# A change to a kernel

A Trainium2 kernel in raw Bass. Each change is traced through the code before it is run; then its result is given, and at the end why.

## The inputs

From the reference program:

~~~python
kernel_name = 'mk_sandwich_d1_jaxref_r4_6f48b5'
~~~

The reference program's inputs, by name, type and shape:

~~~text
L0_attn_x: float32 [4, 1024, 256]
L0_attn_w1: float32 [256, 256]
L0_attn_w2: float32 [256, 256]
L0_attn_w3: float32 [256, 256]
L0_attn_conv_w: float32 [256, 1, 3]
L0_attn_conv_b: float32 [256]
L0_attn_A_w: float32 [512, 256]
L0_attn_A_b: float32 [512]
L0_attn_B_w: float32 [512, 256]
L0_attn_B_b: float32 [512]
L0_attn_C_w: float32 [256, 512]
L0_attn_C_b: float32 [256]
L0_attn_D_w: float32 [256, 256]
L0_attn_D_b: float32 [256]
L0_attn_dl_w: float32 [512, 256]
L0_attn_dl_b: float32 [512]
L0_ffn_ln_gamma: float32 [256]
L0_ffn_ln_beta: float32 [256]
L0_ffn_router_w: float32 [256, 8]
L0_ffn_gate_up_w: float32 [8, 256, 2048]
L0_ffn_down_w: float32 [8, 1024, 256]
L0_ffn_shared_gate_up_w: float32 [256, 512]
L0_ffn_shared_down_w: float32 [256, 256]
~~~

## The kernel

This version passes the check below. Parts that the changes do not touch are left out, as marked.

~~~python
import concourse.bass as bass
from concourse import mybir
from contextlib import ExitStack
F32 = mybir.dt.float32
F32R = mybir.dt.float32r
I32 = mybir.dt.int32
ALU = mybir.AluOpType
ACT = mybir.ActivationFunctionType
AX = mybir.AxisListType
P = 128
B, L, D, H = 4, 1024, 256, 512
E, F, FS, K = 8, 1024, 256, 2
T = B * L
DC, HC, FC, SC = D // P, H // P, F // P, FS // P
HALF = 512
HT = HALF // P
LT = L // P
TT = T // P
EPS = 1e-5
CLIP = 10.0
LINEAR = 16.0
DL_AT, A_AT, B_AT = 0, DC * H, DC * 2 * H
C_AT = DC * 3 * H
DD_AT = C_AT + HC * D
W_COLS = DD_AT + DC * D
W1_AT, W2_AT, W3_AT = 0, DC * D, 2 * DC * D
RT_AT = 3 * DC * D
F_COLS = RT_AT + DC * E
SGU_AT, SDN_AT = 0, DC * 2 * FS
S_COLS = SDN_AT + SC * D
V_CW, V_CB = 0, 3 * DC
V_AB = V_CB + DC
V_BB, V_DLB = V_AB + HC, V_AB + 2 * HC
V_CDB = V_DLB + HC
V_G, V_BE = V_CDB + 2 * DC, V_CDB + 3 * DC
V_COLS = V_BE + DC
G = 256
GT = G // P
NS = E + 1
NP = ((T * K + E * (P - 1)) // P - NS) // GT
SLOTS = NP + NS
LEAD, BODY, REPEATS = 5, 4, 8
CW = 4 * P + D
MAXG = T // G + 1
CAP = T + G
ROW = D + 4
ID, CODE, SECOND, MORE = D, D + 1, D + 2, D + 3
SPARE = E * CAP
WB = E * FC // B
# ... lines 50 to 58 stand in the diff
    with ExitStack() as ctx:
        def sb(name, shape, dt=F32):
            return ctx.enter_context(nc.sbuf_tensor(name, shape, dt))
        def sem(name):
            return ctx.enter_context(nc.semaphore(name))
        w_both = sb("w_both", [P, 2 * W_COLS + HALF // 8], F32R)
        xs_hi = sb("xs_hi", [P, DC, L], F32R)
        xs_lo = sb("xs_lo", [P, DC, L], F32R)
        h_hi = [sb(f"h_hi{i}", [P, HC, HALF], F32R) for i in range(2)]
        h_lo = [sb(f"h_lo{i}", [P, HC, HALF], F32R) for i in range(2)]
        x_in = sb("x_in", [P, LT, D])
        u = sb("u", [P, DC, L + 2])
        cv = sb("cv", [P, DC, L])
        delta = sb("delta", [P, 2, HALF])
        decay = sb("decay", [P, 2, HALF])
        a_cum = sb("a_cum", [P, HALF])
        bx = sb("bx", [P, HALF])
        h = sb("h", [P, 2, HALF])
        carry_a = sb("carry_a", [P, HC])
        carry_h = sb("carry_h", [P, HC])
        s = sb("s", [P, DC, HALF])
        g = sb("g", [P, DC, HALF])
        xr = sb("xr", [P, HT, D])
        xnt = sb("xnt", [P, XS, DC, HALF])
        w_sh = sb("w_sh", [P, S_COLS])
        n2 = sb("n2", [P, 2, HT, ROW])
        cdb = sb("cdb", [P, DC])
        knee = sb("knee", [P, HC])
        linear = sb("linear", [P, 1])
        st = sb("st", [P, LT, 6])
        mv = sb("mv", [P, LT, 2])
        ve = sb("ve", [P, LT])
        rs = sb("rs", [P, LT])
        nm = sb("nm", [P, LT])
        st2 = sb("st2", [P, 2 * HT, 6])
        mv2 = sb("mv2", [P, 2 * HT, 2])
        ve2 = sb("ve2", [P, HT])
        rs2 = sb("rs2", [P, HT])
        nm2 = sb("nm2", [P, HT])
        ve4 = sb("ve4", [P, HT])
        rs4 = sb("rs4", [P, HT])
        nm4 = sb("nm4", [P, HT])
        top = sb("top", [P, LT])
        prob = sb("prob", [P, LT, E])
        total = sb("total", [P, LT])
        pick = [sb(f"pick{k}", [P, LT, E]) for k in range(K)]
        val = [sb(f"val{k}", [P, LT]) for k in range(K)]
        desc = sb("desc", [P, LT, E])
        score = sb("score", [P, LT, E])
        best = sb("best", [P, LT])
        both_flat = sb("both", [P, E * LT])
        run_flat = sb("run_sum", [P, E * LT])
        count = sb("count", [P, E])
        offset = sb("offset", [P, E])
# ... lines 113 to 120 stand in the diff
        start_row, limits, number = tables
        star = sb("star", [P, 3], I32)
        star_f, star_top, star_code, star_groups = [sb(f"star_{i}", [P, 1]) for i in ("f", "top", "code", "groups")]
        star_mask = sb("star_mask", [P, E])
        end_row = sb("end_row", [P, E], I32)
        n_all, pairs, kept, groups = [sb(name, [P, E]) for name in ("n_all", "pairs", "kept", "groups")]
        singles, single_end, single_start, single_base = [sb(f"single_{name}", [P, E]) for name in ("count", "end", "start", "base")]
        group_end = sb("group_end", [P, E + 1])
        past, passed = [decay[:, 0, i * 256:i * 256 + NP * E].rearrange("p (g e) -> p g e", e=E) for i in range(2)]
        over = decay[:, 1, 0:E * MAXG].rearrange("p (e j) -> p e j", e=E)
        unused, expert_f, passed_f, row_f, starred = [decay[:, 1, (4 + i) * 48:(4 + i) * 48 + NP] for i in range(5)]
        steady, fresh = [decay[:, 1, (9 + i) * 48:(9 + i) * 48 + NS] for i in range(2)]
        single_ring = [nc.alloc_sbuf_tensor_at(f"single_ring{at}", [P, places, PLACE if places > 1 else W_ROW], F32R, offset=at)
                       for at, places in ((XNT_AT, 5), (H_AT, 2), (FULL_AT, 1))]
        banks = [ctx.enter_context(nc.psum_tensor(f"bank{i}", [P, HALF], F32)) for i in range(8)]
        w_raw_loaded = [sem(f"w_raw_loaded{i}") for i in range(len(weights))]
        vec_loaded = sem("vec_loaded")
        w_full_loaded = [sem(f"w_full_loaded{i}") for i in range(len(full))]
        w_hi_ready, w_lo_ready = sem("w_hi_ready"), sem("w_lo_ready")
        pad_set, consts_made = sem("pad_set"), sem("consts_made")
        steps, ends_ready, ends_cleared = sem("plan_steps"), sem("ends_ready"), sem("ends_cleared")
        x_loaded = [sem(f"x_loaded{i}") for i in range(2)]
        xr_loaded = sem("xr_loaded")
        x1_stored = sem("x1_stored")
        scattered = [sem(f"scattered{i}") for i in range(2)]
        meta_done = sem("meta_done")
        w_sh_loaded = sem("w_sh_loaded")
        sg_done, su_done, sd_done = sem("sh_gate_done"), sem("sh_up_done"), sem("sh_down_done")
        s_clipped, s_silu, s_hid, s_out = sem("sh_clipped"), sem("sh_silu"), sem("sh_hid"), sem("sh_out")
        s_stored = [[sem(f"sh_stored{i}{f}") for f in range(2)] for i in range(2)]
        stats_seen = sp_seen = pool_seen = sem("mixer_waits_seen")
        cdb_made = sem("cdb_made")
        x_order, a_order, d_order, start_made = sem("x_order"), sem("a_order"), sem("d_order"), sem("start_made")
        a_aggr, d_aggr = sem("a_aggr"), sem("d_aggr")
        root_a, root_d = sem("root_a"), sem("root_d")
        mv_ready, rs_ready, xn_ready = sem("mv_ready"), sem("rs_ready"), sem("xn_ready")
# ... lines 157 to 169 left out
        x1_ready, mv3_ready, rs4_ready, n2_ready = sem("x1_ready"), sem("mv3_ready"), sem("rs4_ready"), sem("n2_ready")
        t2_done, xnt_ready, logits_done = sem("t2_done"), sem("xnt_ready"), sem("logits_done")
        shifted, probs_exp, counted = sem("shifted"), sem("probs_exp"), sem("counted")
        counts_done, route_steps, slots_ready = sem("counts_done"), sem("route_steps"), sem("slots_ready")
        e_raw_loaded = [sem(f"e_raw_loaded{i}") for i in range(WS)]
        e_stored = [sem(f"e_split_stored{i}") for i in range(WS)]
        e_hi_made, e_lo_made = sem("e_hi_made"), sem("e_lo_made")
        before_set, before_made = sem("before_set"), sem("before_made")
        star_steps, star_ready, plan_ready = sem("star_steps"), sem("star_ready"), sem("plan_ready")
        def free(engine, what):
            if what == "x_ps":
                engine.wait_ge(yn_ready, 2 * B + 1)
            elif what == "gu_ps":
                engine.wait_ge(s_hid, 4 * B)
            elif what == "down_ps":
                engine.wait_ge(s_out, 4 * B)
                engine.wait_ge(slots_ready, B + 2)
            elif what == "xg":
                engine.wait_ge(s_done, 4 * B + 2)
                engine.wait_ge(cv_ready, 4 * B + 2)
            elif what == "gate":
                engine.wait_ge(xs_lo_ready, 4 * B)
                engine.wait_ge(plan_ready, 1)
            elif what == "tables":
                engine.wait_ge(plan_ready, 2)
            elif what == "x1":
                engine.wait_ge(x1_stored, 16 + 32 * B)
            elif what == "acc":
                engine.wait_ge(ends_cleared, 16 * (E + 2))
                for i in range(2):
                    for f in range(2):
                        engine.wait_ge(s_stored[i][f], 16 * sum(buf_of(k) == i for k in range(2 * B)))
        flat = lambda v: v.rearrange("p a b -> p (a b)")
        quad = lambda v: v.rearrange("p (a b c) -> p a b c", a=2, b=2)
        xs_flat = [flat(v[:, :, :]) for v in (xs_hi, xs_lo)]
        h_flat = [flat(v[:, :, :]) for v in h_lo]
# ... lines 206 to 218 stand in the diff
                 hg_home, hg_lo_home,
                 quad(cv_flat[:, 4 * G:4 * G + 2 * GT * D]), acc, x1, flat(xr[:, :, :]))
        e_sync, e_gpsimd, e_tensor, e_scalar, e_vector = experts(
            nc, ctx, w_s, xs_dram, acc_dram, x1_dram, out, group_expert, group_change, group_row, group_code, vec, ident, neg_half,
            homes, banks, star, free)
        block = ctx.enter_context(nc.Block())
        raw_w = xnt[:, :, :, :].rearrange("p s c l -> p (s c l)")
        y_n = g[:, :, :].rearrange("p c l -> p (c l)").rearrange("p (t d) -> p t d", d=D)
        LINKS = 17 + 2 * K
        UNITS = [(half, j) for half in range(2) for j in range(HC)]
        NU = len(UNITS)
        ROUTER = (9, 12, 13, 14)
        xt = cv
        counts = banks[5][:, LT * E:(LT + 2) * E]
        hid = [t[:, :, :] for t in (h, delta)]
        sh = [[a_cum[:, :].rearrange("p (t d) -> p t d", d=D), bx[:, :].rearrange("p (t d) -> p t d", d=D)],
              [x_in[:, 0:2, :], x_in[:, 2:4, :]]]
        def round_of(b, half):
            return (b, 0, LT) if b < B - 1 else (b + half, half * HT, HT)
        def hid_of(k):
            return hid[0 if k < B - 1 else k % 2]
        def buf_of(k):
            return 0 if k < B - 1 else k % 2
        def sh_of(k):
            return sh[buf_of(k)]
        def used(k):
            return 16 * sum(buf_of(i) == buf_of(k) for i in range(k))
        ORDER = {
            "sync":
                "x0/1 x1/1 n0/0 n1/0 xr0/0 n2/0 n3/0 n4/0 n5/0 n6/0 n7/0 n8/0 n9/0 n10/0 spare/0 n11/0 n12/0 n13/0 n14/0 n15/0 "
                "st0/0 n0/1 xr1/0 n1/1 sh/0 n2/1 x0/2 n3/1 n4/1 x1/2 n5/1 n6/1 st1/0 n7/1 n8/1 n9/1 n10/1 xr0/1 n11/1 n12/1 n13/1 "
                "x0/3 x1/3 n14/1 st0/1 n15/1 xr1/1 n0/2 sh/1 n1/2 n2/2 n3/2 n4/2 st1/1 n5/2 n6/2 xr0/2 n7/2 n8/2 n9/2 n10/2 n11/2 "
                "n12/2 n13/2 sh/2 st0/2 n14/2 xr1/2 n15/2 n0/3 n1/3 n2/3 n3/3 st1/2 n4/3 n5/3 xr0/3 n6/3 n7/3 n8/3 n9/3 st0/3 n10/3 "
                "xr1/3 n11/3 rw/3 st1/3 n12/3 sh/3 n13/3 n14/3 n15/3 sh/4 sh/5 ww/3 sh/6",
            "tensor":
# ... lines 254 to 265 left out
                "d0.11/3 x0/3 g1/6 d1.7/3 x1/3 d1.8/3 y0/5 d1.9/3 y1/5 g0/7 d1.11/3 g1/7 y0/6 y1/6 y0/7 y1/7",
            "scalar":
# ... lines 268 to 289 left out
                "d1.8/3 s0/6 e0/5 x1/3 s1/6 d1.10/3 e1/5 s0/7 s1/7 e0/6 e1/6 e0/7 e1/7",
            "vector":
# ... lines 292 to 309 left out
                "x0/3 w14/3 clip0/6 w15/3 times0/6 clip1/6 d1.10/3 x1/3 times1/6 d1.11/3 clip0/7 d1.12/3 clip1/7 times0/7 times1/7",
            "gpsimd":
                "m0/0 m1/0 m0/1 lo0/0 lo1/0 lo2/0 lo3/0 tab/0 lo4/0 m1/1 lo5/0 d0.5/0 lo6/0 lo7/0 d0.6/0 d1.5/0 d1.6/0 lo0/1 lo1/1 "
                "lo2/1 lo3/1 m0/2 m1/2 lo4/1 lo5/1 d0.5/1 lo6/1 lo7/1 d0.12/0 d0.13/0 d0.14/0 d0.15/0 d0.6/1 d1.5/1 d1.12/0 d1.13/0 "
                "d1.14/0 d1.6/1 d1.15/0 lo0/2 lo1/2 lo2/2 lo3/2 lo4/2 m0/3 lo5/2 m1/3 d0.5/2 lo6/2 lo7/2 d0.12/1 d0.13/1 d0.6/2 "
                "d0.14/1 d0.15/1 d1.12/1 d1.13/1 d1.5/2 d1.14/1 d1.15/1 lo0/3 d1.6/2 lo1/3 lo2/3 lo3/3 lo4/3 d0.5/3 lo5/3 lo6/3 "
                "lo7/3 d0.12/2 d0.13/2 d0.14/2 d0.15/2 d1.12/2 d1.13/2 d0.6/3 d1.14/2 d1.15/2 d1.5/3 d1.6/3 d0.12/3 d0.13/3 d0.14/3 "
                "d0.15/3 d1.12/3 d1.13/3 d1.14/3 d1.15/3",
        }
        def run(name, stages):
            for word in ORDER[name].split():
                stage, b = word.split("/")
                kind = stage.rstrip("0123456789.")
                stages[kind](int(b), *(int(i) for i in stage[len(kind):].split(".") if i))
        def W(hi_lo, at, c, width, lo=0, n=P):
            return hi_lo[:, at + c * width + lo:at + c * width + lo + n]
        @block.sync
        def _(sp):
            rows_of_star, weights_of_star, third_rows, other_groups = e_sync(sp)
            def load_x(b, half):
                sp.dma_start(x_in[:, half * HT:(half + 1) * HT, :], x[b, rows_of(half), :].rearrange("(t p) d -> p t d", p=P)
                             ).then_inc(x_loaded[half], 16)
            def passed(semaphore, value):
                sp.wait_ge(semaphore, value)
                sp.sem_inc(sp_seen, 1)
            def rows_of(half):
                return slice(half * HALF, (half + 1) * HALF)
            def load_xr(b, half):
                k = b * 2 + half
                passed(x1_stored, k * 16 + 16)
                passed(n2_ready, k + 1)
                sp.dma_start(xr[:, :, :], x[b, rows_of(half), :].rearrange("(t p) d -> p t d", p=P)).then_inc(xr_loaded, 16)
            def store_x1(b, half):
                passed(x1_ready, b * 2 + half + 1)
                sp.dma_start(x1_dram[b, rows_of(half), :].rearrange("(t p) d -> p t d", p=P), xr[:, :, :]).then_inc(x1_stored, 16)
            def store_shared(k):
                for f in range(2):
                    rows = slice(k * HALF + f * 2 * P, k * HALF + (f + 1) * 2 * P)
                    sp.wait_ge(s_out, 2 * k + f + 1)
# ... lines 349 to 354 stand in the diff
                ahead = c + WS - 1
                if ahead < B * WB:
                    if c > 0:
                        sp.wait_ge(e_stored[ahead % WS], ahead // WS * 48)
# ... lines 359 to 367 stand in the diff
            spare = pad[:, :, :].rearrange("p m d -> p (m d)")
            load_x(0, 0)
            load_x(0, 1)
            for n in range(2):
                load_weights(raw_w, *weights[n], w_raw_loaded[n])
            load_weights(w_full, *full[0], w_full_loaded[0])
            sp.dma_start(vec[:, :], consts).then_inc(vec_loaded, 16)
            for n in range(2, len(weights)):
                load_weights(raw_w, *weights[n], w_raw_loaded[n])
            for n in range(1, len(full)):
                load_weights(w_full, *full[n], w_full_loaded[n])
            for at, src, chunks in shared:
                sp.dma_start(w_sh[:, at:at + chunks * src.shape[1]].rearrange("p (c n) -> p c n", c=chunks),
                             src.rearrange("(c p) n -> p c n", p=P)).then_inc(w_sh_loaded, 16)
            for n in range(WS - 1):
                load_raw(n)
            def spare_rows(b):
                sp.wait_ge(consts_made, 2)
                sp.dma_start(xs_dram[SPARE:SPARE + G, :].rearrange("(p m) d -> p (m d)", p=P), spare).then_inc(ends_cleared, 16)
                sp.wait_ge(start_made, 1)
                sp.dma_start(acc_dram[T:T + G, :].rearrange("(p m) d -> p (m d)", p=P), zeros[:, 0:GT * D]).then_inc(ends_cleared, 16)
            def next_x(b, half):
                passed(t1_done, (b - 1) * 4 + 2 * half + 2)
                load_x(b, half)
            def first_rows(b):
                sp.wait_ge(star_ready, 1)
                sp.wait_ge(cv_ready, 4 * B + 2)
                for half in range(2):
                    sp.wait_ge(scattered[half], (B - 1) * 16 * HT * K)
                rows_of_star(b)
                rows_of_star(b, 1)
            def first_weights(b):
                sp.wait_ge(s_done, 4 * B + 2)
                for i in range(WS):
                    sp.wait_ge(e_stored[i], 48 * ((B * WB - 1 - i) // WS + 1))
                weights_of_star()
            run("sync", {"rw": first_rows, "ww": first_weights, "spare": spare_rows, "x": next_x, "n": lambda b, n: next_chunk(b, n), "xr": load_xr, "st": store_x1,
                         "sh": store_shared})
            sp.wait_ge(ends_ready, 1)
            for e in range(E):
                row = sp.value_load(end_row[0:1, e:e + 1], min_val=e * CAP, max_val=e * CAP + T)
                sp.dma_start(xs_dram[bass.ds(row, G), :].rearrange("(p m) d -> p (m d)", p=P), spare).then_inc(ends_cleared, 16)
            store_shared(2 * B - 1)
            sp.wait_ge(plan_ready, 1)
            third_rows()
            sp.wait_ge(ends_cleared, 16 * (E + 2))
            for half in range(2):
                sp.wait_ge(scattered[half], B * 16 * HT * K)
            other_groups()
        @block.tensor
        def _(pe):
            first_turn, all_groups = e_tensor(pe)
            def product(out, hi, lo, x_hi, x_lo, first, last):
                nc.tensor.matmul(out, hi, x_hi, start=first, stop=False)
                nc.tensor.matmul(out, hi, x_lo, start=False, stop=False)
                return nc.tensor.matmul(out, lo, x_hi, start=False, stop=last)
            def full(out, w, x, first, last):
                return nc.tensor.matmul(out, w, x, start=first, stop=last)
            def x_turn(b, n):
                half, c = n // 2, n % 2
                if c == 0:
                    pe.wait_ge(xn_ready, 2 * b + half + 1)
                if n == 0:
                    pe.wait_ge(bx_ready, b * NU + 2)
                    if b == 0:
                        pe.wait_ge(consts_made, 1)
                for t in range(HT):
                    i = nc.tensor.transpose(banks[n][:, t * P:(t + 1) * P],
                                            x_in[:, half * HT + t, c * P:(c + 1) * P], ident[:, :])
                i.then_inc(t1_done, 1)
            def u_product(b, n):
                half, o = n // 2, n % 2
                cols = slice(half * HALF, (half + 1) * HALF)
                if b == 0 and n == 0:
# ... lines 442 to 476 left out
            def d_stage(b, half, d):
# ... lines 478 to 521 left out
                if d in (7, 8):
                    c = d - 7
                    if c == 0:
                        pe.wait_ge(n2_ready, k + 2)
                        pe.wait_ge(slots_ready, b + 1 if b < B - 1 else b + half + 1)
# ... lines 527 to 556 left out
            def sh_gate(k, f):
                if f == 0:
                    pe.wait_ge(w_sh_loaded, 32)
                    pe.wait_ge(u_copied, min(k + 2, B) * 4)
                    pe.wait_ge(bx_ready, min(k + 1, B) * NU + 2)
# ... lines 562 to 583 left out
        def _(act):
# ... lines 585 to 591 left out
            def split_high(b, n):
# ... lines 593 to 595 left out
                nc.scalar.activation(w_hi[:, cols], raw_w[:, cols], ACT.Copy).then_inc(w_hi_ready, 1)
# ... lines 597 to 602 left out
            def copy_xt(b, n):
# ... lines 604 to 607 left out
                nc.scalar.activation(xt[:, c, half * HALF:(half + 1) * HALF], banks[n][:, :], ACT.Copy).then_inc(xt_ready, 1)
            def copy_u(b, n):
# ... lines 610 to 613 left out
                nc.scalar.activation(u[:, o, 1 + half * HALF:1 + (half + 1) * HALF], banks[n][:, :], ACT.Copy).then_inc(u_copied, 1)
# ... lines 615 to 627 left out
            def round_xs(b, n):
# ... lines 629 to 632 left out
                nc.scalar.activation(xs_hi[cols], cv[cols], ACT.Copy).then_inc(xs_hi_ready, 1)
# ... lines 634 to 654 left out
            def round_h(b, n):
                half, j = UNITS[n]
                act.wait_ge(h_ready, b * NU + n + 1)
                nc.scalar.activation(h_hi[half][:, j, :], h[:, n % 2, :], ACT.Copy).then_inc(h_hi_ready, 1)
# ... lines 659 to 667 left out
                    nc.scalar.activation(s[:, o, :], banks[6 + o][:, :], ACT.Identity, bias=cdb[:, o:o + 1]).then_inc(s_ready, 1)
                if d in (2, 3):
                    o = d - 2
                    take_table("silu")
                    if o == 0 and k > 0:
                        act.wait_ge(x1_ready, k)
                    act.wait_ge(g_done, 2 * k + o + 1)
                    nc.scalar.activation(g[:, o, :], banks[6 + o][:, :], ACT.Silu).then_inc(g_ready, 1)
                if d == 6:
                    act.wait_ge(rs2_ready, k + 1)
                    for t in range(HT):
                        i = nc.scalar.activation(y_n[:, t, :], banks[6 + t // 2][:, (t % 2) * D:(t % 2 + 1) * D],
                                                 ACT.Identity, bias=nm2[:, t:t + 1], scale=rs2[:, t:t + 1])
                    i.then_inc(yn_ready, 1)
                if d == 16:
                    act.wait_ge(rs4_ready, k + 1)
                    if not (isinstance(k, int) and k < 2):
                        act.wait_ge(scattered[half], k // 2 * 16 * HT * K)
                    for t in range(HT):
                        i = nc.scalar.activation(n2[:, half, t, 0:D], xr[:, t, :], ACT.Identity, bias=nm4[:, t:t + 1],
                                                 scale=rs4[:, t:t + 1])
                    i.then_inc(n2_ready, 1)
                if d in (7, 8):
                    c = d - 7
                    act.wait_ge(t2_done, 2 * k + c + 1)
                    if k == 0:
                        act.wait_ge(w_lo_ready, len(weights))
                    nc.scalar.activation(xnt[:, k % XS, c, :], banks[5][:, :], ACT.Identity,
                                         bias=vec[:, V_BE + c:V_BE + c + 1],
                                         scale=vec[:, V_G + c:V_G + c + 1]).then_inc(xnt_ready, 1)
                if d == 10:
                    r, first, n = round_of(b, half)
                    take_table("exp_ln")
                    act.wait_ge(shifted, r + 1)
                    nc.scalar.activation(prob[:, 0:n, :], prob[:, 0:n, :], ACT.Exp).then_inc(probs_exp, 1)
            def w_stage(b, n):
                c = b * WB + n
# ... lines 705 to 711 stand in the diff
                nc.scalar.activation(hid_of(k)[:, f, :], hid_of(k)[:, f, :], ACT.Silu).then_inc(s_silu, 1)
            def sh_copy(k, f):
                act.wait_ge(sd_done, 2 * k + f + 1)
                if used(k):
                    act.wait_ge(s_stored[buf_of(k)][f], used(k))
                nc.scalar.activation(sh_of(k)[f], banks[4][:, :].rearrange("p (t d) -> p t d", d=D), ACT.Copy).then_inc(s_out, 1)
            run("scalar", {"p": split_high, "N": normalise_x, "t": copy_xt, "u": copy_u, "c": conv_middle, "S": silu_cv, "r": round_xs,
                           "be": below_unit, "exp": exp_unit, "ln": ln_unit, "abar": decay_unit, "hi": round_h, "d": d_stage, "w": w_stage,
                           "s": sh_silu, "e": sh_copy, "x": first_hi})
            all_groups()
# ... lines 722 to 728 stand in the diff
                i.then_inc(order, 1)
                dve.wait_ge(order, count)
                dve.sem_inc(stats_seen, 1)
                for t in range(n):
                    i = nc.vector.bn_aggr(out[:, t, :], stats[:, t, :])
                i.then_inc(aggregated, 1)
                dve.wait_ge(aggregated, all_tiles)
                nc.vector.tensor_scalar(out[:, :, 0], out[:, :, 0], -1.0, None, ALU.mult)
                nc.vector.tensor_scalar(var, out[:, :, 1], by, shift, ALU.mult, ALU.add).then_inc(ready, 1)
            def split_low(b, n):
                at, src, chunks = weights[n]
                cols = slice(at, at + chunks * src.shape[1])
                dve.wait_ge(w_hi_ready, n + 1)
                nc.vector.tensor_tensor(w_lo[:, cols], raw_w[:, cols], w_hi[:, cols], ALU.subtract).then_inc(w_lo_ready, 1)
            def bias_sum(b):
                dve.wait_ge(vec_loaded, 16)
                nc.vector.memset(linear[:, :], LINEAR)
                nc.vector.tensor_scalar(knee[:, :], vec[:, V_DLB:V_DLB + HC], -1.0, LINEAR, ALU.mult, ALU.add)
                nc.vector.tensor_tensor(cdb[:, :], vec[:, V_CDB:V_CDB + DC], vec[:, V_CDB + DC:V_CDB + 2 * DC],
                                        ALU.add).then_inc(cdb_made, 1)
            def x_moments(b, half):
                tiles = slice(half * HT, (half + 1) * HT)
                dve.wait_ge(x_loaded[half], b * 16 + 16)
                moments(lambda t: x_in[:, half * HT + t, :], st[:, tiles, :], mv[:, tiles, :], HT, x_order, b * 2 + half + 1,
                        a_aggr, b * 2 + half + 1, ve[:, tiles], 1.0, EPS, mv_ready)
            def conv_sides(b, n):
                half, o = n // 2, n % 2
                at = half * HALF
                cols = (slice(None), o, slice(at, at + HALF))
                dve.wait_ge(cv0_ready, b * 4 + n + 1)
                nc.vector.scalar_tensor_tensor(out=cv[cols], in0=u[:, o, at:at + HALF],
                                               scalar=vec[:, V_CW + 3 * o:V_CW + 3 * o + 1],
                                               in1=cv[cols], op0=ALU.mult, op1=ALU.add).then_inc(a_order, 1)
                dve.wait_ge(a_order, b * 4 + n + 1)
                nc.vector.scalar_tensor_tensor(out=cv[cols], in0=u[:, o, at + 2:at + HALF + 2],
# ... lines 764 to 823 left out
            def d_stage(b, half, d):
# ... lines 825 to 845 left out
                both, run_sum = [flat[:, 0:E * n].rearrange("p (e t) -> p e t", t=n) for flat in (both_flat, run_flat)]
# ... lines 847 to 883 left out
                    nc.vector.tensor_tensor(rows[:, :, MORE:MORE + 1].rearrange("p t k -> p (t k)"), bests,
                                            totals, ALU.mult)
                    nc.vector.tensor_copy(rows[:, :, ID:ID + 1].rearrange("p t k -> p (t k)").bitcast(I32),
                                          tok_id[:, b * LT + first:b * LT + first + n])
                if d == 12:
                    dve.wait_ge(counts_done, r + 1)
                    link(nc.vector.tensor_tensor(offset[:, :], fill[:, :], counts[:, 0:E], ALU.add), 13)
                    nc.vector.tensor_tensor(fill[:, :], fill[:, :], counts[:, E:2 * E], ALU.add)
                    link(nc.vector.tensor_tensor(offset[:, :], offset[:, :], count[:, :], ALU.add), 14)
                    link(nc.vector.tensor_tensor(offset[:, :], offset[:, :], run_sum[:, :, n - 1], ALU.subtract), 15)
                    link(nc.vector.tensor_tensor(run_sum[:, :, :], run_sum[:, :, :],
                                                 offset[:, :].unsqueeze(2).to_broadcast([P, E, n]), ALU.add), 16)
                    for m in range(K):
                        link(nc.vector.tensor_tensor(scores, picks[m],
                                                     run_sum[:, :, :].rearrange("p e t -> p t e"), ALU.mult), 17 + 2 * m)
                        link(nc.vector.tensor_reduce(slot_round[:, 0:n, m:m + 1], scores, AX.X, ALU.add), 18 + 2 * m)
                    nc.vector.tensor_copy(slot_now[:, :, :, :].rearrange("p h t k -> p (h t) k")[:, first:first + n, :],
                                          slot_round[:, 0:n, :]).then_inc(slots_ready, 1)
            nc.vector.memset(neg_half[:, :], -0.5)
            nc.vector.memset(ones[:, :], 1.0)
            nc.vector.memset(zeros[:, :], 0.0).then_inc(start_made, 1)
            for edge in (0, L + 1):
                nc.vector.memset(u[:, :, edge:edge + 1], 0.0)
            for e in range(E):
                nc.vector.memset(desc[:, :, e:e + 1], float(E - e))
                i = nc.vector.memset(fill[:, e:e + 1], float(e * CAP - 1))
            i.then_inc(start_made, 1)
            dve.wait_ge(start_made, 2)
            dve.sem_inc(slots_ready, 1)
            dve.sem_inc(yn_ready, 1)
            dve.sem_inc(route_steps, 1)
            dve.sem_inc(delta_ready, 2)
            dve.sem_inc(da_ready, 2)
            dve.sem_inc(bx_ready, 2)
            dve.sem_inc(cv_ready, 2)
            dve.sem_inc(n2_ready, 1)
# ... lines 920 to 926 stand in the diff
                if buf_of(k) == 0:
                    dve.wait_ge(h_lo_ready, min(k + 1, B) * NU + 2)
                else:
                    dve.wait_ge(da_ready, B * NU + 2)
                if k >= 1:
                    dve.wait_ge(sd_done, 2 * k if k < B else 2 * k - 2)
                nc.vector.tensor_scalar(hid_of(k)[:, f, :], banks[2 * f][:, :], CLIP, -CLIP,
                                        ALU.min, ALU.max).then_inc(s_clipped, 1)
            def sh_times(k, f):
                dve.wait_ge(s_silu, 2 * k + f + 1)
                dve.wait_ge(su_done, 2 * k + f + 1)
                nc.vector.tensor_tensor(hid_of(k)[:, f, :], banks[2 * f + 1][:, :], hid_of(k)[:, f, :],
                                        ALU.mult).then_inc(s_hid, 1)
            def fullest(b):
                def chosen(i, step):
                    i.then_inc(star_steps, 1)
                    dve.wait_ge(star_steps, step)
                chosen(nc.vector.tensor_tensor(star_mask[:, :], fill[:, :], start_row[:, :], ALU.subtract), 1)
                chosen(nc.vector.tensor_reduce(star_top[:, :], star_mask[:, :], AX.X, ALU.max), 2)
                chosen(nc.vector.tensor_tensor(star_mask[:, :], star_mask[:, :], star_top[:, :].to_broadcast([P, E]), ALU.is_equal), 3)
                chosen(nc.vector.tensor_tensor(star_mask[:, :], star_mask[:, :], desc[:, 0, :], ALU.mult), 4)
                chosen(nc.vector.tensor_reduce(star_code[:, :], star_mask[:, :], AX.X, ALU.max), 5)
                chosen(nc.vector.tensor_tensor(star_mask[:, :], star_mask[:, :], star_code[:, :].to_broadcast([P, E]), ALU.is_equal), 6)
                chosen(nc.vector.tensor_scalar(star_f[:, :], star_code[:, :], -1.0, float(E), ALU.mult, ALU.add), 7)
                nc.vector.tensor_copy(star[:, 0:1], star_f[:, :])
                for par in range(2):
                    i = nc.vector.tensor_scalar(star[:, 1 + par:2 + par], star_f[:, :], float(CAP), float(par * G), ALU.mult, ALU.add)
                i.then_inc(star_ready, 1)
            run("vector", {"x": first_lo, "star": fullest, "m": x_moments, "p": split_low, "k": bias_sum, "c": conv_sides, "r": xs_remainder, "dt": delta_unit, "da": da_unit,
                           "ac": acum_unit, "bx": bx_unit, "h": h_unit, "d": d_stage, "w": w_stage,
                           "clip": sh_clip, "times": sh_times})
            n = [0]
            dve.wait_ge(consts_made, 2)
            def planned(i):
                n[0] += 1
                i.then_inc(steps, 1)
# ... lines 963 to 995 left out
            planned(nc.vector.scalar_tensor_tensor(out=unused[:, :], in0=row_f[:, :], scalar=float(-(CAP // G)), in1=past[:, :, E - 1],
                                                op0=ALU.add, op1=ALU.mult))
            planned(nc.vector.tensor_tensor(row_f[:, :], row_f[:, :], unused[:, :], ALU.subtract))
            planned(nc.vector.tensor_scalar(row_f[:, :], row_f[:, :], float(G), None, ALU.mult))
# ... lines 1000 to 1002 left out
            def plan_singles(step):
# ... lines 1004 to 1018 left out
                if step == 3:
                    planned(nc.vector.scalar_tensor_tensor(out=single_base[:, :], in0=kept[:, :], scalar=float(G), in1=start_row[:, :],
# ... lines 1021 to 1048 left out
        def _(pool):
# ... lines 1050 to 1054 left out
            def make_tables(b):
# ... lines 1056 to 1060 left out
                for j in range(MAXG):
                    nc.gpsimd.memset(limits[:, :, j:j + 1], float(j * G - 1))
# ... lines 1063 to 1105 left out
TC = 4
NC = TT // TC
def token_rows(dram):
    return dram.rearrange("b l d -> (b l) d").rearrange("(c t p) d -> c p t d", t=TC, p=P)
def experts(nc, ctx, w_s, xs_dram, acc_dram, x1_dram, out, group_expert, group_change, group_row, group_code, vec, ident, neg_half,
            homes, banks, star, free):
    def sb(name, shape, dt=F32):
        return ctx.enter_context(nc.sbuf_tensor(name, shape, dt))
# ... lines 1114 to 1116 left out
    ring, w_single, rows, xg_hi, xg_lo, xg_f, gate, hg_hi, hg_lo, y, acc, x1, small = homes
    gu_hi, gu_lo = [[v[:, at:at + 4 * P] for v in ring] for at in (GU_HI, GU_LO)]
    d_hi, d_lo = [[v[:, at:at + D] for v in ring] for at in (D_HI, D_LO)]
    by_chunk = lambda v: v.rearrange("p (m c k) -> p c m k", m=2, c=DC)
    places = [v[:, k, :] for v in w_single for k in range(v.shape[1])]
    gus_hi, gus_lo = [[by_chunk(v[:, at:at + 4 * P]) for v in places] for at in (GU_HI, GU_LO)]
    ds_hi, ds_lo = [[v[:, at:at + D] for v in places] for at in (D_HI, D_LO)]
# ... lines 1124 to 1127 left out
    cells = NC * TC
# ... lines 1129 to 1137 left out
    x_ps = [banks[6][:, c * G:(c + 1) * G] for c in range(DC)]
    turned_ps = [banks[7][:, k * G:(k + 1) * G] for k in range(2)]
    single_loaded, h_turned = sem("single_loaded"), sem("h_turned")
    loaded = [sem(f"chunk_loaded{f}") for f in range(FC)]
# ... lines 1142 to 1156 left out
    def sync(sp):
        def next_rows(i, n):
            to = (n + 1) % 2
            rows_of_slot, tiles = (P, 1) if single(n + 1) else (G, GT)
# ... lines 1161 to 1163 left out
            sp.dma_start(rows[:, to, 0:tiles, :], xs_dram[bass.ds(row, rows_of_slot), :].rearrange("(t p) d -> p t d", p=P)
                         ).then_inc(rows_loaded[to], 16)
        def load_chunk(f, e, **cond):
            sp.dma_start(ring[f].bitcast(F32), w_s[e, f, :, :], **cond).then_inc(loaded[f], 16)
        def load_singles(part, e, wanted):
            first = sum(v.shape[1] for v in w_single[0:part])
            to = w_single[part].bitcast(F32)
            sp.dma_start(to, w_s[e, first:first + to.shape[1], :, :].rearrange("f p c -> p f c"), cond=wanted).then_inc(single_loaded, 16)
        def turn(i, n):
# ... lines 1173 to 1181 left out
            for f in range(FC):
                sp.wait_ge(down_done, before(i, last, steps_at) + f + 1 + FC)
                if f == FC - 2 and single(n - 1):
# ... lines 1185 to 1188 left out
                if loads_single and f == 0:
# ... lines 1190 to 1192 left out
                    if n > BODY:
                        sp.wait_ge(down_done, before(i, n - n % BODY, steps_at) + FC // 2 + FC)
                if loads_single and f < len(w_single):
                    load_singles(f, e_single, wanted)
        def first_rows(b, par=0):
            row = sp.value_load(star[0:1, 1 + par:2 + par], min_val=0, max_val=SPARE)
            sp.dma_start(rows[:, par, :, :], xs_dram[bass.ds(row, G), :].rearrange("(t p) d -> p t d", p=P)
                         ).then_inc(rows_loaded[par], 16)
        def first_weights():
            e = sp.value_load(star[0:1, 0:1], min_val=0, max_val=E - 1)
            for f in range(FC):
                load_chunk(f, e)
        def others():
            def move_x1(c):
                if c % 2 == 0:
                    sp.dma_start(token_rows(out)[c, :, :, :], token_rows(x1_dram)[c, :, :, :]).then_inc(x1_moved, 16)
                else:
                    sp.dma_start(x1[c // 2], token_rows(x1_dram)[c, :, :, :]).then_inc(x1_moved, 16)
            free(sp, "x1")
# ... lines 1212 to 1221 left out
            for c in range(NC):
                sp.dma_start(acc[c], acc_dram[c * TC * P:(c + 1) * TC * P, :].rearrange("(t p) d -> p t d", p=P)
# ... lines 1224 to 1230 left out
    def gpsimd(pool):
# ... lines 1232 to 1241 left out
        def rest():
            free(pool, "acc")
            slots(pool, add_y)
            def root(c):
                pool.wait_ge(moments, c + 1)
                nc.gpsimd.tensor_tensor(rs[:, c, :], ve[:, c, :], neg_half[:, 0:TC], ALU.pow).then_inc(rooted, 1)
# ... lines 1248 to 1262 left out
    def tensor(pe):
# ... lines 1264 to 1273 left out
        def gate_up(i, n, f):
# ... lines 1275 to 1279 left out
            for m, at in enumerate((0, 2 * P)):
                out = gu_ps[f % 2][:, m * G:(m + 1) * G]
# ... lines 1282 to 1287 left out
        def gate_up_single(i, n, j):
# ... lines 1289 to 1293 left out
            for half in range(2):
                f = 2 * j + half
                out = gu_ps[j % 2][:, half * G:(half + 1) * G]
# ... lines 1297 to 1309 left out
        def down(i, n, f):
# ... lines 1311 to 1314 left out
            if single(n):
                out = down_ps[par][0][:, 0:D]
                for half in range(2):
# ... lines 1318 to 1320 left out
                    k = nc.tensor.matmul(out, hg_lo[f][:, toks], ds_hi[at], start=False, stop=at == FC - 1)
            else:
                for t in range(GT):
# ... lines 1324 to 1327 left out
                    k = nc.tensor.matmul(out, hg_lo[home_of(f)][:, toks], d_hi[f], start=False, stop=f == FC - 1)
# ... lines 1329 to 1356 left out
    def scalar(act):
        def rows_hi(i, n, c):
            act.wait_ge(x_turned, c + 1 if n == 0 else before(i, n, one) * DC + DC)
            par, width = n % 2, P if single(n) else G
# ... lines 1361 to 1366 left out
        def h_high(i, n, f):
            if single(n):
                act.wait_ge(h_turned, before(i, n, ones_at) * (FC // 2) + f + 1)
                nc.scalar.activation(hg_hi[f], turned_ps[f % 2], ACT.Copy).then_inc(h_hi_ready, 1)
            else:
                act.wait_ge(h_ready, before(i, n, steps_at) + f + 1 + 2)
                nc.scalar.activation(hg_hi[home_of(f)], gate[:, f % 4, :], ACT.Copy).then_inc(h_hi_ready, 1)
# ... lines 1374 to 1391 left out
        def rest():
            act.sem_inc(down_done, FC)
# ... lines 1394 to 1396 left out
            for c in range(NC):
                act.wait_ge(rs_ready, c + 1)
                for t in range(TC):
# ... lines 1400 to 1403 left out
    def vector(dve):
        def rows_lo(i, n, c):
            par, width = n % 2, P if single(n) else G
# ... lines 1407 to 1409 left out
        def copy_y(i, n):
            par = n % 2
            dve.wait_ge(down_done, before(i, n, steps_at) + steps_at(n) + FC)
# ... lines 1413 to 1437 left out
        def turn(i, n, plan_singles):
            for f in range(steps_at(n)):
# ... lines 1440 to 1443 left out
                else:
                    half, gate_ps, up_ps = gate[:, f % 4, :], gu_ps[f % 2][:, 0:G], gu_ps[f % 2][:, G:2 * G]
# ... lines 1446 to 1464 left out
        def rest(plan_singles):
# ... lines 1466 to 1470 left out
            def moments_of(c):
                dve.wait_ge(acc_loaded[c], 16)
                for t in range(TC):
# ... lines 1474 to 1477 left out
                for t in range(TC):
# ... lines 1479 to 1483 left out
            def add_x1(c):
# ... lines 1485 to 1487 left out
                nc.vector.tensor_tensor(acc[c], acc[c], x1[c // 2], ALU.add).then_inc(sum_ready, 1)
# ... lines 1489 to 1497 left out
def steps_at(n):
    return FC // 2 if single(n) else FC
# ... lines 1500 to 1514 left out
def home_of(f):
    return 4 if f == FC - 2 else f % 4
# ... lines 1517 to 1520 left out
def program(nc, d, out):
    scratch = lambda name, shape: nc.dram_tensor(name, shape, F32, kind="Internal").ap()
    x1_dram = scratch("x1_scratch", (B, L, D))
    xs_dram = scratch("xs_scratch", (SPARE + G, ROW))
    acc_dram = scratch("acc_scratch", (T + G, D))
    w_s = scratch("w_split", (E, FC, P, W_ROW))
    with ExitStack() as ctx:
        def sb(name, shape, dt=F32):
            return ctx.enter_context(nc.sbuf_tensor(name, shape, dt))
# ... lines 1530 to 1550 left out
def kernel(**inputs):
# ... lines 1552 to 1560 left out
    gu = a["f_gate_up_w"].reshape(E, DC, P, 2, FC, P).transpose(0, 4, 2, 3, 1, 5).reshape(E, FC, P, 4 * P)
    arrays["w_e"] = np.concatenate([gu, a["f_down_w"].reshape(E, FC, P, D)], axis=3)
# ... lines 1563 to 1567 left out
    out = nc.dram_tensor("out", (B, L, D), F32, kind="ExternalOutput").ap()
    program(nc, d, out)
    return run(nc, [arrays], core_ids=[0]).results[0]["out"]
~~~

## The check

Each version is built for the chip and then run in the instruction-level simulator with its race detector on. The run must end, and the outputs must be finite and agree with the reference within bounds. A version can fail by a data race, a semaphore race, a deadlock, NaN or inf, wrong values, a read of memory that it has not written, or a refusal by the build. The simulator fills memory that was never written with NaN and refuses most reads of bytes that still belong to an earlier tile.

## Change 1, to the kernel above

~~~diff
--- before.py
+++ after.py
@@ -50,9 +50,9 @@
 WS = 3
 R_AT = 0
 H_AT, XNT_AT, FULL_AT = 146560, 162944, 220224
-D_HI, GU_HI = 0, D + 16
-GU_LO, D_LO = GU_HI + 4 * P, GU_HI + 8 * P
-W_ROW, PLACE = D_LO + D, 1600
+D_HI, D_LO, PAD = 0, D, 16
+GU_HI, GU_LO = 2 * D + PAD, 2 * D + PAD + 4 * P
+W_ROW, PLACE = GU_LO + 4 * P, 1600
 XS = 5
 def mixer(nc, x, w_e, w_s, weights, full, consts, shared, xs_dram, x1_dram, acc_dram, fill, vec, ident,
           tok_id, pad, zeros, neg_half, tables, group_expert, group_change, group_row, group_code, out):
@@ -113,8 +113,8 @@
         before = sb("before", [P, P])
         slot_round = sb("slot_round", [P, LT, K])
         slot_now = sb("slot_now", [P, 2, HT, K], I32)
-        e_raw = sb("e_raw", [P, WS, CW])
-        e_high = sb("e_high", [P, WS, CW + 16])
+        e_both = sb("e_both", [P, 2, WS, PAD + CW])
+        e_high, e_raw = e_both[:, 0, :, PAD:PAD + CW], e_both[:, 1, :, PAD:PAD + CW]
         w_full = sb("w_full", [P, F_COLS])
         ones = sb("ones", [P, HALF])
         w_hi, w_lo = w_both[:, 0:W_COLS], w_both[:, W_COLS:2 * W_COLS]
@@ -206,13 +206,15 @@
         ring = [w_both[:, f * PLACE:f * PLACE + W_ROW] for f in range(FC - 3)] + [v[:, 0:W_ROW] for v in (h_flat[1], *xs_flat)]
         u_flat, cv_flat, x_flat = flat(u[:, :, :]), flat(cv[:, :, :]), flat(x_in[:, :, :])
         x_home = [flat(v[:, :, :])[:, 0:2 * DC * G] for v in h_hi]
-        lo_at = (FC - 3) * PLACE - 32
-        hg_home = [h_flat[0][:, 16 + i * G:16 + (i + 1) * G] for i in range(4)] + [h_flat[0][:, 32 + 4 * G + 32:32 + 5 * G + 32]]
-        hg_lo_home = [w_both[:, lo_at + i * G:lo_at + (i + 1) * G] for i in range(4)] + [h_flat[0][:, 80 + 5 * G:80 + 6 * G]]
+        lo_at = (FC - 3) * PLACE + 16
+        even_at = 4 * G + 64
+        hg_home = [h_flat[0][:, 16 + i * G:16 + (i + 1) * G] for i in range(4)] + [h_flat[0][:, even_at:even_at + G]]
+        hg_lo_home = [w_both[:, lo_at + i * G:lo_at + (i + 1) * G] for i in range(4)] + [h_flat[0][:, even_at + G:even_at + 2 * G]]
         by_tile = lambda v: v.rearrange("p (t d) -> p t d", d=D)
         acc = [by_tile(flat(xnt[:, k, :, :])) for k in range(XS)] + [by_tile(x_flat[:, k * TC * D:(k + 1) * TC * D]) for k in range(2)]
         acc += [by_tile(flat(s[:, :, :]))]
-        x1 = [by_tile(flat(v[:, :, :])[:, k * TC * D:(k + 1) * TC * D]) for v in (e_raw, e_high) for k in range(2)]
+        e_flat = e_both[:, :, :, :].rearrange("p h s c -> p (h s c)")
+        x1 = [by_tile(e_flat[:, k * TC * D:(k + 1) * TC * D]) for k in range(4)]
         homes = (ring, [v[:, :, 0:W_ROW] for v in single_ring], quad(u_flat[:, R_AT:R_AT + 2 * GT * ROW]), quad(x_home[0]), quad(x_home[1]),
                  u_flat[:, R_AT + 2 * GT * ROW:R_AT + 2 * GT * ROW + DC * G].rearrange("p (c g) -> p c g", g=G),
                  cv_flat[:, 0:4 * G].rearrange("p (i g) -> p i g", g=G),
@@ -349,6 +351,8 @@
                     sp.dma_start(acc_dram[rows, :].rearrange("(t p) d -> p t d", p=P), sh_of(k)[f]).then_inc(s_stored[buf_of(k)][f], 16)
             def load_raw(c):
                 sp.dma_start(e_raw[:, c % WS, :], w_e[c // FC, c % FC, :, :]).then_inc(e_raw_loaded[c % WS], 16)
+            def halves(v):
+                return v.rearrange("p (h c) -> p h c", h=2)
             def next_chunk(b, n):
                 c = b * WB + n
                 slot = c % WS
@@ -359,9 +363,9 @@
                     load_raw(ahead)
                 sp.wait_ge(e_lo_made, b * WB + n + 1)
                 to = w_s[b * 2 + n // FC, n % FC, :, :]
-                sp.dma_start(to[:, GU_HI:GU_LO], e_high[:, slot, 0:4 * P]).then_inc(e_stored[slot], 16)
-                sp.dma_start(to[:, D_HI:GU_HI], e_high[:, slot, 4 * P:CW + 16]).then_inc(e_stored[slot], 16)
-                sp.dma_start(to[:, GU_LO:W_ROW], e_raw[:, slot, :]).then_inc(e_stored[slot], 16)
+                sp.dma_start(to[:, 2 * D:GU_LO], e_both[:, 0, slot, 0:PAD + 4 * P]).then_inc(e_stored[slot], 16)
+                sp.dma_start(to[:, GU_LO:W_ROW], e_raw[:, slot, 0:4 * P]).then_inc(e_stored[slot], 16)
+                sp.dma_start(halves(to[:, 0:2 * D]), e_both[:, :, slot, PAD + 4 * P:PAD + CW]).then_inc(e_stored[slot], 16)
             def load_weights(to, at, src, chunks, loaded):
                 sp.dma_start(to[:, at:at + chunks * src.shape[1]].rearrange("p (c n) -> p c n", c=chunks),
                              src.rearrange("(c p) n -> p c n", p=P)).then_inc(loaded, 16)
@@ -705,7 +709,7 @@
                 act.wait_ge(e_raw_loaded[c % WS], c // WS * 16 + 16)
                 if c >= WS:
                     act.wait_ge(e_stored[c % WS], c // WS * 48)
-                nc.scalar.activation(e_high[:, (b * WB + n) % WS, 0:CW].bitcast(F32R), e_raw[:, (b * WB + n) % WS, :], ACT.Copy).then_inc(e_hi_made, 1)
+                nc.scalar.activation(e_high[:, (b * WB + n) % WS, :].bitcast(F32R), e_raw[:, (b * WB + n) % WS, :], ACT.Copy).then_inc(e_hi_made, 1)
             def sh_silu(k, f):
                 take_table("silu")
                 act.wait_ge(s_clipped, 2 * k + f + 1)
@@ -722,7 +726,7 @@
         @block.vector
         def _(dve):
             seeds, first_lo, all_groups = e_vector(dve)
-            nc.vector.memset(e_high[:, :, CW:CW + 16], 0.0)
+            nc.vector.memset(e_both[:, :, :, 0:PAD], 0.0)
             def moments(source, stats, out, n, order, count, aggregated, all_tiles, var, by, shift, ready):
                 for t in range(n):
                     i = nc.vector.bn_stats(stats[:, t, :], source(t))
@@ -920,7 +924,7 @@
             seeds()
             def w_stage(b, n):
                 dve.wait_ge(e_hi_made, b * WB + n + 1)
-                nc.vector.tensor_tensor(e_raw[:, (b * WB + n) % WS, :], e_raw[:, (b * WB + n) % WS, :], e_high[:, (b * WB + n) % WS, 0:CW],
+                nc.vector.tensor_tensor(e_raw[:, (b * WB + n) % WS, :], e_raw[:, (b * WB + n) % WS, :], e_high[:, (b * WB + n) % WS, :],
                                         ALU.subtract).then_inc(e_lo_made, 1)
             def sh_clip(k, f):
                 dve.wait_ge(sg_done, 2 * k + f + 1)
~~~

### Trace

1. The diff in order.
 - Row constants: D_HI=0, D_LO=256, PAD=16, GU_HI=528, GU_LO=1040, W_ROW=1552.
 - `e_raw` and `e_high` become views of `e_both` [P,2,3,784].
 - `lo_at`, `even_at`: new columns for `hg_lo_home`.
 - `x1`: four tiles cut from `e_flat`.
 - `next_chunk`: three stores into `w_s` with new ranges, plus the helper `halves`.
 - ACT and DVE `w_stage`: `e_high` operands without the `0:CW` bound.
 - The memset moves to `e_both[:, :, :, 0:PAD]`.

2. Row layout. CW = 4*128+256 = 768. The old row was D_HI 0..256, pad 256..272, GU_HI 272..784, GU_LO 784..1296, D_LO 1296..1552. The new row is D_HI 0..256, D_LO 256..512, pad 512..528, GU_HI 528..1040, GU_LO 1040..1552. The width is 1552 both times, so `PLACE` 1600 and the width of each ring row hold. Readers cut `v[:, at:at + 4 * P]` and `v[:, at:at + D]` from the same names, so they follow the move.

3. Do the three stores fill the row correctly? The first store is `to[:, 2 * D:GU_LO]`, 512..1040, 528 columns, from `e_both[:, 0, slot, 0:528]`: 16 pad columns, then e_high 0..512 landing at 528. The second is 1040..1552 from `e_raw[:, slot, 0:512]`, 512 columns each side. The third is `halves(to[:, 0:512])`, [P,2,256], from `e_both[:, :, slot, 528:784]`, [P,2,256]. Half 0 is e_high 512..768 into D_HI; half 1 is e_raw 512..768 into D_LO. Every column 0..1552 is written, with the right data. Partitions come from dim 0 on the SBUF side, which is the form the Trainium skill's SBUF page demands.

4. Semaphore counts. Each chunk still makes three increments of 16 on `e_stored[slot]`, 48 per use. Chunk 0: slot 0, `e_lo_made` 1. Chunk 3 returns to slot 0: ACT waits `e_stored[0]` >= 48, and `load_raw(3)`, issued in trip c=1 (ahead=3), waits 3//3*48 = 48. Chunk 63 is slot 0 with 22 uses; `first_weights` waits 48*((63-0)//3+1) = 48*22. Slot 2 ends with chunk 61: 48*(61//3+1) = 48*21. The mixed store reads both halves, and `sp.wait_ge(e_lo_made, b * WB + n + 1)` covers both, because DVE first waits on `e_hi_made`.

5. Who writes the pads? The memset covers columns 0..16 of all six rows before any `w_stage` in DVE order. The store reads only half 0's pad, after `e_lo_made`, whose DVE producer follows the memset with waits on ACT between. Does the initial `load_raw` collide with the memset? It writes columns 16..784 of half 1, the memset 0..16: the bytes are disjoint. The ACT write is likewise confined to 16..784 of half 0.

6. Operands. `e_high[:, slot, :]` and `e_raw[:, slot, :]` are [P,768] on both sides of the ACT copy and the subtract. The offset of 16 floats is element aligned, and `.bitcast(F32R)` keeps four bytes. Both start at partition 0, so the two SBUF inputs of the DVE subtract share a quadrant.

7. Homes. w_both has 2*4608+64 = 9280 columns. ring[4] ends at 4*1600+1552 = 7952. `lo_at` = 5*1600+16 = 8016, four tiles end at 9040: disjoint and in bounds. h_flat[0] has 2048 columns: tiles 16..1040, then `even_at` = 1088..1344, then 1344..1600: no overlap. Does the shift reach weight data that the old place left alone? Old 7968..8992 is w_lo 3360..4384; new is 3408..4432. Both touch the C block and both DD chunks (4096..4352, 4352..4608). In h_lo[0], the old last tile 1360..1616 spans j=2 and j=3, and so does 1344..1600. The set of earlier users is the same.

8. x1. `e_flat` has 4704 columns; four tiles of 1024 end at 4096. Odd c = 1,3,5,7 use indices 0..3. The tiles now cross slot and half boundaries, but they are loaded by SP after `first_weights` has waited for every slot's stores, so all writers and readers of e_both have finished by then.

9. Addresses. Old bytes 3*768*4 + 3*784*4 = 9216+9408 = 18624; new 6*784*4 = 18816, so `w_full`, `ones` and later tensors move up 192 bytes. `FULL_AT` = 220224 is unchanged while `w_full` moves. Does the FULL single place, 1552*4 = 6208 bytes, now hit something live? From xnt to w_full the old distance is 56956 bytes packed, or 57120 if each tensor is rounded to 32. FULL_AT - XNT_AT = 57280. If xnt sits at XNT_AT, the place began 324 or 160 bytes inside old w_full; it now begins 132 inside it, or 32 before it. A small offset of xnt from XNT_AT changes this by tens of bytes.

10. If the head of the place lands before w_full, it lands in the tail of e_both: half 1, slot 2. That row was last read by chunk 61's stores, which SP waited for in `first_weights`. SP itself issues `load_singles` later. x1 stops at column 4096, leaving 608 columns, 2432 bytes, free at the tail, so the later x1 load misses the place too. The other end moves away from `ones`. This closes.

11. Space. With the rounded figure, old w_full is near 220064; add 6208 + 2048 for `ones`, giving 228320. The tensors printed after it (star 32, four star scalars 128, mask 32, end_row 32, eight of 32 = 256, group_end 64) add 544: 228864, and 229056 after the change. The limit is about 224 KiB, leaving about 300 bytes. The place at 220224..226432 in the passing kernel shows that addresses above 208 KiB are in use. Allocations of `experts` stand in left-out lines, so that total cannot be closed; most of its printed buffers come from `homes`.

12. Weighing. No fault followed from any printed line. The riskiest access is the store that reads both halves of e_both into D_HI and D_LO, closed by `sp.wait_ge(e_lo_made, b * WB + n + 1)`. Next is the fixed FULL place: if its head lands in the tail of e_both, the `e_stored` waits in `first_weights` close it. A residue remains for the 192 bytes against the SBUF limit. The forecast is a pass.

Verdict before the run: it passes the check (chance of passing: 83 in 100).

### Result

The version passed the check. It also gave the right result on a Trainium2 chip.

## Why change 1 passed

A near version produced NaN or inf:

~~~text
NonfiniteError: w_split has 2048 nan elements, 1.0309278350515463%
~~~

From that version to this one (the hunks that bear on the fault; 3 others are left out):

~~~diff
--- before.py
+++ after.py
@@ -51,6 +51,6 @@
 R_AT = 0
 H_AT, XNT_AT, FULL_AT = 146560, 162944, 220224
-D_HI, D_LO = 0, D
-GU_HI, GU_LO = 2 * D + 16, 2 * D + 16 + 4 * P
+D_HI, D_LO, PAD = 0, D, 16
+GU_HI, GU_LO = 2 * D + PAD, 2 * D + PAD + 4 * P
 W_ROW, PLACE = GU_LO + 4 * P, 1600
 XS = 5
@@ -114,6 +114,6 @@
         slot_round = sb("slot_round", [P, LT, K])
         slot_now = sb("slot_now", [P, 2, HT, K], I32)
-        e_both = sb("e_both", [P, 2, WS, CW])
-        e_high, e_raw = e_both[:, 0], e_both[:, 1]
+        e_both = sb("e_both", [P, 2, WS, PAD + CW])
+        e_high, e_raw = e_both[:, 0, :, PAD:PAD + CW], e_both[:, 1, :, PAD:PAD + CW]
         w_full = sb("w_full", [P, F_COLS])
         ones = sb("ones", [P, HALF])
@@ -359,10 +360,11 @@
                 if ahead < B * WB:
                     if c > 0:
-                        sp.wait_ge(e_stored[ahead % WS], ahead // WS * 32)
+                        sp.wait_ge(e_stored[ahead % WS], ahead // WS * 48)
                     load_raw(ahead)
                 sp.wait_ge(e_lo_made, b * WB + n + 1)
                 to = w_s[b * 2 + n // FC, n % FC, :, :]
-                sp.dma_start(halves(to[:, GU_HI:W_ROW]), e_both[:, :, slot, 0:4 * P]).then_inc(e_stored[slot], 16)
-                sp.dma_start(halves(to[:, 0:2 * D]), e_both[:, :, slot, 4 * P:CW]).then_inc(e_stored[slot], 16)
+                sp.dma_start(to[:, 2 * D:GU_LO], e_both[:, 0, slot, 0:PAD + 4 * P]).then_inc(e_stored[slot], 16)
+                sp.dma_start(to[:, GU_LO:W_ROW], e_raw[:, slot, 0:4 * P]).then_inc(e_stored[slot], 16)
+                sp.dma_start(halves(to[:, 0:2 * D]), e_both[:, :, slot, PAD + 4 * P:PAD + CW]).then_inc(e_stored[slot], 16)
             def load_weights(to, at, src, chunks, loaded):
                 sp.dma_start(to[:, at:at + chunks * src.shape[1]].rearrange("p (c n) -> p c n", c=chunks),
@@ -725,4 +727,5 @@
         def _(dve):
             seeds, first_lo, all_groups = e_vector(dve)
+            nc.vector.memset(e_both[:, :, :, 0:PAD], 0.0)
             def moments(source, stats, out, n, order, count, aggregated, all_tiles, var, by, shift, ready):
                 for t in range(n):
~~~

The easiest place to break is the 16-column gap between `D_LO` and `GU_HI`: columns 512 to 528 of each `w_s` row. No matmul operand cut by `GU_HI`, `GU_LO`, `D_HI` or `D_LO` covers it, but `load_chunk` copies the whole row `w_s[e, f, :, :]`, so the gap must be written.

The near version stored only `to[:, GU_HI:W_ROW]` and `to[:, 0:2 * D]`, which leaves columns 512 to 528 unwritten. Its message fits exactly: 16 columns on 128 partitions make 2048 elements, and 2048 of 128 * 1552 = 198656 is 1.0309%, one row block. The reading DMA is likely `load_chunk`; the message names only `w_split`.

This version stores `to[:, 2 * D:GU_LO]` from `e_both[:, 0, slot, 0:PAD + 4 * P]`, so the 16 pad columns go out with the gate and up weights. They are zero because `nc.vector.memset(e_both[:, :, :, 0:PAD], 0.0)` precedes every DVE `w_stage`, and SP waits on `e_lo_made`. The other two stores cover 1040 to 1552 and 0 to 512. Three stores give 48 per slot use, which every `e_stored` wait expects. The deciding rule, NaN in unwritten memory, is the check's; the message shows it here.

The trace in hindsight. The forecast was right. Steps 3 and 5 decided it: all columns 0 to 1552 are stored, and the pad is set before it is read. Step 4 is false in "Slot 2 ends with chunk 61": 61 % 3 is 1, and slot 2 ends with chunk 62; its count of 21 uses holds. Step 10 repeats it in "last read by chunk 61's stores": it was chunk 62's, and the wait for 48*21 still covers them. Step 12 ranks the store of both halves as riskiest; the near run points to the pad columns instead.

Steps 9 and 11 rest on a guessed base for `xnt` and guessed rounding, and on the left-out allocations of `experts`. The pass settles that the space sufficed and that the checker found no fault at the `FULL_AT` place.

To carry over. When a change reorders a padded row in DRAM that a later DMA loads whole, add up the stores column by column, gap included, and find who writes the gap's source before the first store.
